# Earlier adjacency and weight loads, and a reordered GpSimd pass over the residual and Laplacian strips

A Trainium2 kernel in raw Bass, reviewed for correctness before it was run.

## The reference

~~~python
import numpy as np
import jax
import jax.numpy as jnp
def _softmax(x, axis=-1):
    return jax.nn.softmax(x, axis=axis)
def _gelu(x):
    return jax.nn.gelu(x, approximate=True)
def _silu(x):
    return jax.nn.silu(x)
def _sigmoid(x):
    return jax.nn.sigmoid(x)
def _layernorm(x, axis=-1, eps=1e-05):
    m = jnp.mean(x, axis=axis, keepdims=True)
    v = jnp.var(x, axis=axis, keepdims=True)
    return (x - m) / jnp.sqrt(v + eps)
def _scatter_add(tgt, idx, src, axis=0):
    return tgt.at[idx].add(src)
def _segment_sum(src, seg, n):
    return jax.ops.segment_sum(src, seg, n)
kernel_name = 'mk_adj_resnorm_d2_adj_r2_4374d4'
def setup_inputs(seed: int=0):
    np.random.seed(seed)
    _w = jnp.asarray
    def _rec_inputs():
        import jax
        import jax.numpy as jnp
        _gk = jax.random.key(seed)
        x = 7.22e-05 + 1 * jax.random.normal(jax.random.fold_in(_gk, 1), (1354, 512), jnp.float32)
        _a = jax.random.bernoulli(jax.random.fold_in(_gk, 2), 0.0118168, (1354, 1354))
        _a = jnp.logical_or(_a, jnp.eye(1354, dtype=bool))
        _af = _a.astype(jnp.float32)
        _af = _af * jax.random.uniform(jax.random.fold_in(_gk, 3), (1354, 1354), jnp.float32, 0.05, 1)
        adj = _af
        return (x, adj)
    x, adj = _rec_inputs()
    def _L0_gnn_setup():
        import jax, jax.numpy as jnp
        import numpy as np
        N = 4096
        IN_FEATURES = 512
        OUT_FEATURES = 512
        key = jax.random.key(seed)
        k_x, k_adj, k_w, k_b = jax.random.split(key, 4)
        x = jax.random.normal(k_x, (N, IN_FEATURES), dtype=jnp.float32)
        adj = jax.random.uniform(k_adj, (N, N), dtype=jnp.float32)
        stdv = 1.0 / np.sqrt(OUT_FEATURES)
        weight = jax.random.uniform(k_w, (IN_FEATURES, OUT_FEATURES), dtype=jnp.float32, minval=-stdv, maxval=stdv)
        bias = jax.random.uniform(k_b, (OUT_FEATURES,), dtype=jnp.float32, minval=-stdv, maxval=stdv)
        return {'x': x, 'adj': adj, 'weight': weight, 'bias': bias}
    _L0_gnn_all = _L0_gnn_setup()
    _L0_gnn_in = {k: v for k, v in _L0_gnn_all.items() if k in ('weight', 'bias')}
    del _L0_gnn_all
    def _L1_gnn_setup():
        import jax, jax.numpy as jnp
        import numpy as np
        N = 4096
        D = 512
        def adjacent_mat(adj):
            adj = adj + jnp.eye(adj.shape[0], dtype=adj.dtype)
            deg = jnp.sum(adj, axis=1)
            dinv = jnp.where(deg > 0, deg ** (-0.5), 0.0).astype(adj.dtype)
            return dinv[:, None] * adj * dinv[None, :]
        key = jax.random.key(seed)
        k1, k2 = jax.random.split(key)
        x = jax.random.normal(k1, (N, D), dtype=jnp.float32)
        Coefficient2 = 1e-08 * jnp.ones((N, N), dtype=jnp.float32)
        A = jax.random.uniform(k2, (N, N), dtype=jnp.float32)
        return {'x': x, 'Coefficient2': Coefficient2, 'A': A}
    _L1_gnn_all = _L1_gnn_setup()
    _L1_gnn_in = {k: v for k, v in _L1_gnn_all.items() if k in ()}
    del _L1_gnn_all
    return {'x': x, 'adj': adj, 'L0_gnn_weight': _L0_gnn_in['weight'], 'L0_gnn_bias': _L0_gnn_in['bias']}
def reference(x, adj, L0_gnn_weight, L0_gnn_bias):
    import jax
    import jax.numpy as jnp
    def _L0_gnn_ref(x, adj, weight, bias):
        import jax, jax.numpy as jnp
        import numpy as np
        N = 4096
        IN_FEATURES = 512
        OUT_FEATURES = 512
        support = jnp.matmul(x, weight)
        output = jnp.matmul(adj, support)
        return output + bias
    def _L1_gnn_ref(x, Coefficient2, A):
        import jax, jax.numpy as jnp
        import numpy as np
        N = 4096
        D = 512
        def adjacent_mat(adj):
            adj = adj + jnp.eye(adj.shape[0], dtype=adj.dtype)
            deg = jnp.sum(adj, axis=1)
            dinv = jnp.where(deg > 0, deg ** (-0.5), 0.0).astype(adj.dtype)
            return dinv[:, None] * adj * dinv[None, :]
        A_c = jax.lax.stop_gradient(A)
        adj = adjacent_mat((A_c + A_c.T) * 0.5)
        y = Coefficient2 @ adj
        y = y @ x
        return y
    x = _layernorm(x + _L0_gnn_ref(x, adj, L0_gnn_weight, L0_gnn_bias), axis=-1)
    x = _layernorm(x + _L1_gnn_ref(x, adj, adj), axis=-1)
    return x
_drawn_inputs = setup_inputs
def setup_inputs(seed=0):
    import zlib
    import numpy as np
    out = dict(_drawn_inputs(seed))
    spreads = {}
    factors = {}
    for name, (base, spread) in spreads.items():
        noise = np.random.default_rng([zlib.crc32(name.encode()), seed]).standard_normal(out[name].shape)
        drawn = base * np.exp(spread * noise) if base else spread * noise
        out[name] = jnp.asarray(drawn.astype(out[name].dtype))
    for name, factor in factors.items():
        out[name] = (out[name] * factor).astype(out[name].dtype)
    return out
~~~

## The kernel before

This version passed the check below.

~~~python
from contextlib import ExitStack
import numpy as np
import concourse.bass as bass
from concourse import mybir
F32 = mybir.dt.float32
F32R = mybir.dt.float32r
ALU = mybir.AluOpType
ACT = mybir.ActivationFunctionType
AX = mybir.AxisListType
P = 128
XW, AS, LAP, AZ = range(4)
EPS = 1e-5
def steps(eng, start, stop, head, tail, step):
    for k in range(start, start + head):
        step(k, k // 2, k % 2)
    first = start + head
    with eng.Fori(0, (stop - tail - first) // 2) as t:
        for k0 in (first, first + 1):
            step(t * 2 + k0, t + k0 // 2, k0 % 2)
    for k in range(stop - tail, stop):
        step(k, k // 2, k % 2)
def known(k, low, high):
    return isinstance(k, int) and low <= k < high
def gcn_resnorm(nc, x_rows, x_strips, w, bias, adj_strips, adjt_strips, out):
    NB, _, D = x_rows.shape
    KB = D // P
    SW = NB * P
    assert NB % 2 == 1 and NB >= 5
    def loads_before(phase, par):
        return sum(1 for s in range(NB * phase) if s % 2 == par and s // NB != LAP)
    with ExitStack() as ctx:
        def sb(name, shape, dt=F32):
            return ctx.enter_context(nc.sbuf_tensor(name, shape, dt))
        def sem(name):
            return ctx.enter_context(nc.semaphore(name))
        raw = [sb(f"raw{i}", [P, SW]) for i in range(2)]
        high = [sb(f"high{i}", [P, SW], F32R) for i in range(2)]
        low = [sb(f"low{i}", [P, SW], F32R) for i in range(2)]
        s_high = sb("s_high", [P, NB, D], F32R)
        s_low = sb("s_low", [P, NB, D], F32R)
        x1_high = sb("x1_high", [P, NB, D], F32R)
        x1_low = sb("x1_low", [P, NB, D], F32R)
        w_raw = sb("w_raw", [P, KB, D])
        lap = sb("lap", [P, NB, SW])
        two_eye = sb("two_eye", [P, P])
        row_parts = sb("row_parts", [P, NB, NB])
        deg = sb("deg", [P, NB])
        deg_pos = sb("deg_pos", [P, NB])
        deg_floor = sb("deg_floor", [P, NB])
        deg_root = sb("deg_root", [P, NB])
        deg_recip = sb("deg_recip", [P, NB])
        deg_square = sb("deg_square", [P, NB])
        deg_factor = sb("deg_factor", [P, NB])
        deg_fine = sb("deg_fine", [P, NB])
        dinv = sb("dinv", [P, NB])
        half_dinv = sb("half_dinv", [P, NB])
        bias_sb = sb("bias_sb", [P, D])
        residual = [sb(f"residual{i}", [P, D]) for i in range(2)]
        total = sb("total", [P, D])
        normed = [sb(f"normed{i}", [P, D]) for i in range(2)]
        stats = sb("stats", [P, 6])
        moments = sb("moments", [P, 2])
        var_eps = sb("var_eps", [P, 1])
        std = sb("std", [P, 1])
        rstd0 = sb("rstd0", [P, 1])
        rstd_sq = sb("rstd_sq", [P, 1])
        rstd_fac = sb("rstd_fac", [P, 1])
        rstd = sb("rstd", [P, 1])
        acc = [ctx.enter_context(nc.psum_tensor(f"acc{i}", [P, D], F32)) for i in range(2)]
        w_loaded = sem("w_loaded")
        w_high_ready = sem("w_high_ready")
        w_low_ready = sem("w_low_ready")
        bias_loaded = sem("bias_loaded")
        raw_loaded = [sem(f"raw_loaded{i}") for i in range(2)]
        adj_loaded = [sem(f"adj_loaded{i}") for i in range(2)]
        x_loaded = [sem(f"x_loaded{i}") for i in range(2)]
        high_ready = sem("high_ready")
        low_ready = sem("low_ready")
        step_done = sem("step_done")
        bank_read = sem("bank_read")
        mover_high = sem("mover_high")
        mover_low = sem("mover_low")
        eye_zeroed = sem("eye_zeroed")
        eye_ready = sem("eye_ready")
        diag_added = sem("diag_added")
        lap_added = sem("lap_added")
        lap_summed = sem("lap_summed")
        deg_step = sem("deg_step")
        deg_rooted = sem("deg_rooted")
        dinv_ready = sem("dinv_ready")
        lap_scaled = sem("lap_scaled")
        residual_ready = sem("residual_ready")
        stats_ready = sem("stats_ready")
        moments_ready = sem("moments_ready")
        var_ready = sem("var_ready")
        std_ready = sem("std_ready")
        rstd0_ready = sem("rstd0_ready")
        rstd_sq_ready = sem("rstd_sq_ready")
        rstd_fac_ready = sem("rstd_fac_ready")
        rstd_ready = sem("rstd_ready")
        normed_ready = sem("normed_ready")
        stored = [sem(f"stored{i}") for i in range(2)]
        block = ctx.enter_context(nc.Block())
        @block.sync
        def _(sp):
            def load_raw(phase, k, kpar, source, width):
                par = (NB * phase + kpar) % 2
                sp.dma_start(raw[par][:, 0:width], source[k]).then_inc(raw_loaded[par], 16)
            load_raw(XW, 0, 0, x_strips, D)
            sp.dma_start(w_raw[:, :, :], w).then_inc(w_loaded, 16)
            load_raw(XW, 1, 1, x_strips, D)
            sp.dma_start(bias_sb[:, :], bias.to_broadcast([P, D])).then_inc(bias_loaded, 16)
            for k in range(2):
                sp.dma_start(residual[(NB * AS + k) % 2][:, :], x_rows[k]).then_inc(
                    x_loaded[(NB * AS + k) % 2], 16)
            def load_x_strip(k, _half, kpar):
                sp.wait_ge(low_ready, k - 1)
                load_raw(XW, k, kpar, x_strips, D)
            steps(sp, 2, NB, 1, 0, load_x_strip)
            def load_adj_strips(k, _half, kpar):
                sp.wait_ge(low_ready, NB * AS + k - 1)
                sp.dma_start(lap[:, k, :], adj_strips[k]).then_inc(adj_loaded[kpar], 16)
                if not known(k, 0, 2):
                    sp.wait_ge(lap_added, k - 1)
                load_raw(AS, k, kpar, adjt_strips, SW)
            steps(sp, 0, NB, 3, 0, load_adj_strips)
            def load_adj_again(k, _half, kpar):
                sp.wait_ge(low_ready, NB * AZ + k - 1)
                load_raw(AZ, k, kpar, adjt_strips, SW)
            steps(sp, 0, NB, 1, 0, load_adj_again)
        @block.gpsimd
        def _(pool):
            pool.memset(two_eye[:, :], 0.0).then_inc(eye_zeroed, 1)
            pool.wait_ge(eye_zeroed, 1)
            pool.affine_select(out=two_eye[:, :], in_=two_eye[:, :], compare_op=ALU.not_equal, fill=2.0,
                               base=0, pattern=[[-1, P]], channel_multiplier=1).then_inc(eye_ready, 1)
            pool.wait_ge(eye_ready, 1)
            pool.wait_ge(bias_loaded, 16)
            def add_adj(k, half, kpar):
                par = (NB * AS + kpar) % 2
                pool.wait_ge(x_loaded[par], half * 16 + 16)
                pool.tensor_tensor(residual[par][:, :], residual[par][:, :], bias_sb[:, :],
                                   ALU.add).then_inc(residual_ready, 1)
                pool.wait_ge(adj_loaded[kpar], half * 16 + 16)
                diag = lap[:, k, bass.ds(k * P, P)]
                pool.tensor_tensor(diag, diag, two_eye[:, :], ALU.add).then_inc(diag_added, 1)
                pool.wait_ge(diag_added, k + 1)
                pool.wait_ge(raw_loaded[par], (half + 1 + loads_before(AS, par)) * 16)
                pool.tensor_tensor(lap[:, k, :], lap[:, k, :], raw[par][:, :],
                                   ALU.add).then_inc(lap_added, 1)
            steps(pool, 0, NB, 1, 0, add_adj)
            pool.wait_ge(dinv_ready, 1)
            scale = half_dinv[:, :].unsqueeze(2).to_broadcast([P, NB, P])
            def scale_strip(k, _half, kpar):
                par = (NB * LAP + kpar) % 2
                pool.wait_ge(low_ready, NB * LAP + k - 1)
                pool.tensor_tensor(raw[par][:, :].rearrange("p (j c) -> p j c", c=P),
                                   lap[:, k, :].rearrange("p (j c) -> p j c", c=P),
                                   scale, ALU.mult).then_inc(lap_scaled, 1)
            steps(pool, 0, NB, 1, 0, scale_strip)
            def add_x1(k, _half, kpar):
                par = (NB * AZ + kpar) % 2
                pool.wait_ge(bank_read, NB if known(k, 0, 2) else NB + k - 1)
                pool.tensor_tensor(residual[par][:, :], x1_high[:, k, :].bitcast(F32),
                                   x1_low[:, k, :].bitcast(F32), ALU.add).then_inc(residual_ready, 1)
            pool.wait_ge(mover_low, 2 * NB)
            steps(pool, 0, NB, 3, 0, add_x1)
        def wait_raw(eng, phase, k, half, kpar):
            par = (NB * phase + kpar) % 2
            if phase == LAP:
                eng.wait_ge(lap_scaled, k + 1)
            else:
                eng.wait_ge(raw_loaded[par], (half + 1 + loads_before(phase, par)) * 16)
        def two_on(phase, k, half, kpar):
            if isinstance(k, int) and k + 2 >= NB:
                k = k + 2 - NB
                return phase + 1, k, k // 2, k % 2
            return phase, k + 2, half + 1, kpar
        @block.scalar
        def _(act):
            def split_high(phase, k, half, kpar):
                par = (NB * phase + kpar) % 2
                width = D if phase == XW else SW
                wait_raw(act, phase, k, half, kpar)
                act.activation(high[par][:, 0:width], raw[par][:, 0:width],
                               ACT.Copy).then_inc(high_ready, 1)
            split_high(XW, 0, 0, 0)
            for kb in range(KB):
                act.wait_ge(w_loaded, 16)
                act.activation(x1_high[:, kb, :], w_raw[:, kb, :], ACT.Copy).then_inc(w_high_ready, 1)
            split_high(XW, 1, 0, 1)
            for phase in range(4):
                def step(k, half, kpar):
                    s = k + NB * phase
                    par = (NB * phase + kpar) % 2
                    after = two_on(phase, k, half, kpar)
                    act.wait_ge(step_done, s + 1)
                    if phase == XW:
                        act.activation(s_high[:, k, :], acc[par][:, :], ACT.Copy).then_inc(mover_high, 1)
                    if phase == LAP:
                        act.activation(s_high[:, k, :], acc[par][:, :], ACT.Copy,
                                       scale=dinv[:, bass.ds(k, 1)]).then_inc(mover_high, 1)
                    if after[0] < 4:
                        split_high(*after)
                    if phase in (AS, AZ):
                        run = k + (0 if phase == AS else NB)
                        act.wait_ge(var_ready, run + 1)
                        act.activation(std[:, :], var_eps[:, :], ACT.Sqrt).then_inc(std_ready, 1)
                    if phase == AS:
                        if not known(k, NB - 2, NB):
                            act.dma_start(residual[par][:, :], x_rows[k + 2]).then_inc(x_loaded[par], 16)
                        if known(k, NB - 3, NB - 2):
                            act.wait_ge(deg_step, 3)
                            act.activation(deg_root[:, :], deg_floor[:, :],
                                           ACT.Sqrt).then_inc(deg_rooted, 1)
                        act.wait_ge(normed_ready, k + 1)
                        act.activation(x1_high[:, k, :], normed[par][:, :],
                                       ACT.Copy).then_inc(mover_high, 1)
                    if phase == AZ:
                        act.wait_ge(normed_ready, run + 1)
                        act.dma_start(out[k], normed[par][:, :]).then_inc(stored[par], 16)
                steps(act, 0, NB, 1, 4 if phase == AS else 2, step)
            for par in range(2):
                act.wait_ge(stored[par], 16 * len(range((par - NB * AZ) % 2, NB, 2)))
        @block.vector
        def _(dve):
            def split_low(phase, k, _half, kpar):
                par = (NB * phase + kpar) % 2
                width = D if phase == XW else SW
                dve.wait_ge(high_ready, k + NB * phase + 1)
                dve.tensor_tensor(low[par][:, 0:width], raw[par][:, 0:width],
                                  high[par][:, 0:width].bitcast(F32),
                                  ALU.subtract).then_inc(low_ready, 1)
            split_low(XW, 0, 0, 0)
            for kb in range(KB):
                dve.wait_ge(w_high_ready, kb + 1)
                dve.tensor_tensor(x1_low[:, kb, :], w_raw[:, kb, :], x1_high[:, kb, :].bitcast(F32),
                                  ALU.subtract).then_inc(w_low_ready, 1)
            split_low(XW, 1, 0, 1)
            def sum_rows(k):
                dve.wait_ge(lap_added, k + 1)
                dve.tensor_reduce(row_parts[:, k, :], lap[:, k, :].rearrange("p (j c) -> p j c", c=P),
                                  AX.X, ALU.add).then_inc(lap_summed, 1)
            def degrees():
                dve.wait_ge(lap_summed, NB)
                dve.tensor_reduce(deg[:, :], row_parts[:, :, :].rearrange("p k j -> p j k"), AX.X,
                                  ALU.add).then_inc(deg_step, 1)
                dve.wait_ge(deg_step, 1)
                dve.tensor_scalar(deg_pos[:, :], deg[:, :], 0.0, None, ALU.is_gt).then_inc(deg_step, 1)
                dve.tensor_scalar(deg_floor[:, :], deg[:, :], 0.5, 2.0 ** -116, ALU.mult,
                                  ALU.max).then_inc(deg_step, 1)
                dve.wait_ge(deg_rooted, 1)
                dve.reciprocal(deg_recip[:, :], deg_root[:, :]).then_inc(deg_step, 1)
                dve.wait_ge(deg_step, 4)
                dve.tensor_tensor(deg_square[:, :], deg_recip[:, :], deg_floor[:, :],
                                  ALU.mult).then_inc(deg_step, 1)
                dve.wait_ge(deg_step, 5)
                dve.tensor_tensor(deg_factor[:, :], deg_square[:, :], deg_recip[:, :],
                                  ALU.mult).then_inc(deg_step, 1)
                dve.wait_ge(deg_step, 6)
                dve.tensor_scalar(deg_fine[:, :], deg_factor[:, :], -0.5, 1.5, ALU.mult,
                                  ALU.add).then_inc(deg_step, 1)
                dve.wait_ge(deg_step, 7)
                dve.tensor_tensor(deg_square[:, :], deg_fine[:, :], deg_recip[:, :],
                                  ALU.mult).then_inc(deg_step, 1)
                dve.wait_ge(deg_step, 8)
                dve.tensor_tensor(dinv[:, :], deg_square[:, :], deg_pos[:, :],
                                  ALU.mult).then_inc(deg_step, 1)
                dve.wait_ge(deg_step, 9)
                dve.tensor_scalar(half_dinv[:, :], dinv[:, :], 0.5, None,
                                  ALU.mult).then_inc(dinv_ready, 1)
            for phase in range(4):
                def step(k, half, kpar):
                    s = k + NB * phase
                    par = (NB * phase + kpar) % 2
                    after = two_on(phase, k, half, kpar)
                    last = known(k, NB - 1, NB)
                    if phase in (XW, LAP):
                        dve.wait_ge(mover_high, s + 1)
                        if phase == XW:
                            ins = dve.tensor_tensor(s_low[:, k, :], acc[par][:, :],
                                                    s_high[:, k, :].bitcast(F32), ALU.subtract)
                        else:
                            ins = dve.scalar_tensor_tensor(out=s_low[:, k, :], in0=acc[par][:, :],
                                                           scalar=dinv[:, bass.ds(k, 1)],
                                                           in1=s_high[:, k, :].bitcast(F32),
                                                           op0=ALU.mult, op1=ALU.subtract)
                        ins.then_inc(mover_low, 1)
                        split_low(*after)
                        return
                    run = k + (0 if phase == AS else NB)
                    dve.wait_ge(step_done, s + 1)
                    dve.wait_ge(residual_ready, run + 1)
                    if phase == AZ:
                        dve.wait_ge(normed_ready, run)
                    dve.tensor_tensor(total[:, :], acc[par][:, :], residual[par][:, :],
                                      ALU.add).then_inc(bank_read, 1)
                    dve.wait_ge(bank_read, run + 1)
                    dve.bn_stats(stats[:, :], total[:, :]).then_inc(stats_ready, 1)
                    dve.wait_ge(stats_ready, run + 1)
                    if after[0] < 4 and not last:
                        split_low(*after)
                    dve.bn_aggr(moments[:, :], stats[:, :]).then_inc(moments_ready, 1)
                    dve.wait_ge(moments_ready, run + 1)
                    dve.tensor_scalar(var_eps[:, :], moments[:, 1:2], EPS, None,
                                      ALU.add).then_inc(var_ready, 1)
                    dve.wait_ge(std_ready, run + 1)
                    dve.reciprocal(rstd0[:, :], std[:, :]).then_inc(rstd0_ready, 1)
                    dve.wait_ge(rstd0_ready, run + 1)
                    dve.scalar_tensor_tensor(out=rstd_sq[:, :], in0=var_eps[:, :], scalar=rstd0[:, 0:1],
                                             in1=rstd0[:, :], op0=ALU.mult,
                                             op1=ALU.mult).then_inc(rstd_sq_ready, 1)
                    dve.wait_ge(rstd_sq_ready, run + 1)
                    dve.tensor_scalar(rstd_fac[:, :], rstd_sq[:, :], -0.5, 1.5, ALU.mult,
                                      ALU.add).then_inc(rstd_fac_ready, 1)
                    dve.wait_ge(rstd_fac_ready, run + 1)
                    dve.tensor_tensor(rstd[:, :], rstd_fac[:, :], rstd0[:, :],
                                      ALU.mult).then_inc(rstd_ready, 1)
                    dve.wait_ge(rstd_ready, run + 1)
                    if phase == AZ and not known(k, 0, 2):
                        dve.wait_ge(stored[par], half * 16)
                    dve.tensor_scalar(normed[par][:, :], total[:, :], moments[:, 0:1], rstd[:, 0:1],
                                      ALU.subtract, ALU.mult).then_inc(normed_ready, 1)
                    if phase == AS:
                        if known(k, 0, 1):
                            sum_rows(0)
                            sum_rows(1)
                        if not known(k, NB - 2, NB):
                            sum_rows(k + 2)
                        if known(k, NB - 3, NB - 2):
                            degrees()
                        dve.wait_ge(mover_high, s + 1)
                        dve.tensor_tensor(x1_low[:, k, :], normed[par][:, :],
                                          x1_high[:, k, :].bitcast(F32),
                                          ALU.subtract).then_inc(mover_low, 1)
                    if after[0] < 4 and last:
                        split_low(*after)
                head, tail = {XW: (1, 2), AS: (1, 4), LAP: (1, 2), AZ: (3, 2)}[phase]
                steps(dve, 0, NB, head, tail, step)
        @block.tensor
        def _(pe):
            pe.wait_ge(w_low_ready, KB)
            for phase in range(4):
                movers = (x1_high, x1_low) if phase in (XW, LAP) else (s_high, s_low)
                inner = KB if phase == XW else NB
                def step(k, half, kpar):
                    s = k + NB * phase
                    par = (NB * phase + kpar) % 2
                    pe.wait_ge(low_ready, s + 1)
                    before = phase - 1 if known(k, 0, 2) else phase
                    if before in (XW, LAP):
                        pe.wait_ge(mover_low, s - 1)
                    elif before in (AS, AZ):
                        pe.wait_ge(bank_read, s - 1 - NB * (before + 1) // 2)
                    for j in range(inner):
                        if phase != XW and known(k, 0, 1):
                            pe.wait_ge(mover_low, NB * (phase - 1) + j + 1)
                        cols = slice(j * P, (j + 1) * P)
                        pe.matmul(acc[par][:, :], high[par][:, cols], movers[0][:, j, :],
                                  start=(j == 0), stop=False)
                        pe.matmul(acc[par][:, :], high[par][:, cols], movers[1][:, j, :],
                                  start=False, stop=False)
                        product = pe.matmul(acc[par][:, :], low[par][:, cols], movers[0][:, j, :],
                                            start=False, stop=(j == inner - 1))
                    product.then_inc(step_done, 1)
                steps(pe, 0, NB, 3, 0, step)
def kernel(x, adj, L0_gnn_weight, L0_gnn_bias):
    import concourse.bacc as bacc
    from concourse.bass_utils import run_bass_kernel_spmd
    x, adj, w, bias = (np.asarray(a) for a in (x, adj, L0_gnn_weight, L0_gnn_bias))
    n, d = x.shape
    nb, kb = -(-n // P), d // P
    x_pad = np.zeros((nb * P, d), x.dtype)
    x_pad[:n] = x
    adj_pad = np.zeros((nb * P, nb * P), adj.dtype)
    adj_pad[:n, :n] = adj
    rows = adj_pad.reshape(nb, P, nb, P)
    arrays = {
        "x_rows": x_pad.reshape(nb, P, d),
        "x_strips": x_pad.reshape(nb, P, kb, P).transpose(0, 3, 2, 1).reshape(nb, P, kb * P),
        "w": w.reshape(kb, P, d).transpose(1, 0, 2),
        "bias": bias.reshape(1, d),
        "adj_strips": rows.transpose(2, 1, 0, 3).reshape(nb, P, nb * P),
        "adjt_strips": rows.transpose(0, 3, 2, 1).reshape(nb, P, nb * P),
    }
    arrays = {name: np.ascontiguousarray(a) for name, a in arrays.items()}
    nc = bacc.Bacc("TRN2", target_bir_lowering=False, num_devices=1)
    args = [nc.dram_tensor(name, a.shape, mybir.dt.from_np(a.dtype), kind="ExternalInput").ap()
            for name, a in arrays.items()]
    out = nc.dram_tensor("out", (nb, P, d), F32, kind="ExternalOutput").ap()
    gcn_resnorm(nc, *args, out)
    result = run_bass_kernel_spmd(nc, [arrays], core_ids=[0])
    return result.results[0]["out"].reshape(nb * P, d)[:n]
~~~

## The change

The change starts work sooner. The weight arrives in four blocks with one semaphore each, so the first matmuls need only their own block. The plain adjacency strips stream into `lap` during the XW phase instead of the AS phase. GpSimd builds the Laplacian strips up to two ahead of the bias additions, and the transposed strips are paced by the GpSimd addition that consumes them.

~~~diff
--- before.py
+++ after.py
@@ -66,9 +66,9 @@
         rstd_sq = sb("rstd_sq", [P, 1])
         rstd_fac = sb("rstd_fac", [P, 1])
         rstd = sb("rstd", [P, 1])
         acc = [ctx.enter_context(nc.psum_tensor(f"acc{i}", [P, D], F32)) for i in range(2)]
-        w_loaded = sem("w_loaded")
+        w_loaded = [sem(f"w_loaded{i}") for i in range(KB)]
         w_high_ready = sem("w_high_ready")
         w_low_ready = sem("w_low_ready")
         bias_loaded = sem("bias_loaded")
         raw_loaded = [sem(f"raw_loaded{i}") for i in range(2)]
@@ -106,25 +106,33 @@
             def load_raw(phase, k, kpar, source, width):
                 par = (NB * phase + kpar) % 2
                 sp.dma_start(raw[par][:, 0:width], source[k]).then_inc(raw_loaded[par], 16)
             load_raw(XW, 0, 0, x_strips, D)
-            sp.dma_start(w_raw[:, :, :], w).then_inc(w_loaded, 16)
+            for kb in range(KB):
+                sp.dma_start(w_raw[:, kb, :], w[:, kb, :]).then_inc(w_loaded[kb], 16)
             load_raw(XW, 1, 1, x_strips, D)
             sp.dma_start(bias_sb[:, :], bias.to_broadcast([P, D])).then_inc(bias_loaded, 16)
             for k in range(2):
                 sp.dma_start(residual[(NB * AS + k) % 2][:, :], x_rows[k]).then_inc(
                     x_loaded[(NB * AS + k) % 2], 16)
-            def load_x_strip(k, _half, kpar):
+            def load_adj_strip(k, half, kpar):
+                if not known(k, 0, 2):
+                    sp.wait_ge(adj_loaded[kpar], half * 16)
+                sp.dma_start(lap[:, k, :], adj_strips[k]).then_inc(adj_loaded[kpar], 16)
+            load_adj_strip(0, 0, 0)
+            load_adj_strip(1, 0, 1)
+            def load_x_strip(k, half, kpar):
                 sp.wait_ge(low_ready, k - 1)
                 load_raw(XW, k, kpar, x_strips, D)
+                load_adj_strip(k, half, kpar)
             steps(sp, 2, NB, 1, 0, load_x_strip)
-            def load_adj_strips(k, _half, kpar):
-                sp.wait_ge(low_ready, NB * AS + k - 1)
-                sp.dma_start(lap[:, k, :], adj_strips[k]).then_inc(adj_loaded[kpar], 16)
-                if not known(k, 0, 2):
+            def load_adjt_strip(k, _half, kpar):
+                if known(k, 0, 2):
+                    sp.wait_ge(low_ready, NB * AS + k - 1)
+                else:
                     sp.wait_ge(lap_added, k - 1)
                 load_raw(AS, k, kpar, adjt_strips, SW)
-            steps(sp, 0, NB, 3, 0, load_adj_strips)
+            steps(sp, 0, NB, 3, 0, load_adjt_strip)
             def load_adj_again(k, _half, kpar):
                 sp.wait_ge(low_ready, NB * AZ + k - 1)
                 load_raw(AZ, k, kpar, adjt_strips, SW)
             steps(sp, 0, NB, 1, 0, load_adj_again)
@@ -135,21 +143,27 @@
             pool.affine_select(out=two_eye[:, :], in_=two_eye[:, :], compare_op=ALU.not_equal, fill=2.0,
                                base=0, pattern=[[-1, P]], channel_multiplier=1).then_inc(eye_ready, 1)
             pool.wait_ge(eye_ready, 1)
             pool.wait_ge(bias_loaded, 16)
-            def add_adj(k, half, kpar):
+            def add_bias(k, half, kpar):
                 par = (NB * AS + kpar) % 2
                 pool.wait_ge(x_loaded[par], half * 16 + 16)
                 pool.tensor_tensor(residual[par][:, :], residual[par][:, :], bias_sb[:, :],
                                    ALU.add).then_inc(residual_ready, 1)
+            def add_adj(k, half, kpar):
+                par = (NB * AS + kpar) % 2
                 pool.wait_ge(adj_loaded[kpar], half * 16 + 16)
                 diag = lap[:, k, bass.ds(k * P, P)]
                 pool.tensor_tensor(diag, diag, two_eye[:, :], ALU.add).then_inc(diag_added, 1)
                 pool.wait_ge(diag_added, k + 1)
                 pool.wait_ge(raw_loaded[par], (half + 1 + loads_before(AS, par)) * 16)
                 pool.tensor_tensor(lap[:, k, :], lap[:, k, :], raw[par][:, :],
                                    ALU.add).then_inc(lap_added, 1)
-            steps(pool, 0, NB, 1, 0, add_adj)
+                if not known(k, 0, 2):
+                    add_bias(k - 2, half - 1, kpar)
+            steps(pool, 0, NB, 3, 0, add_adj)
+            for k in (NB - 2, NB - 1):
+                add_bias(k, k // 2, k % 2)
             pool.wait_ge(dinv_ready, 1)
             scale = half_dinv[:, :].unsqueeze(2).to_broadcast([P, NB, P])
             def scale_strip(k, _half, kpar):
                 par = (NB * LAP + kpar) % 2
@@ -185,9 +199,9 @@
                 act.activation(high[par][:, 0:width], raw[par][:, 0:width],
                                ACT.Copy).then_inc(high_ready, 1)
             split_high(XW, 0, 0, 0)
             for kb in range(KB):
-                act.wait_ge(w_loaded, 16)
+                act.wait_ge(w_loaded[kb], 16)
                 act.activation(x1_high[:, kb, :], w_raw[:, kb, :], ACT.Copy).then_inc(w_high_ready, 1)
             split_high(XW, 1, 0, 1)
             for phase in range(4):
                 def step(k, half, kpar):
@@ -338,9 +352,8 @@
                 head, tail = {XW: (1, 2), AS: (1, 4), LAP: (1, 2), AZ: (3, 2)}[phase]
                 steps(dve, 0, NB, head, tail, step)
         @block.tensor
         def _(pe):
-            pe.wait_ge(w_low_ready, KB)
             for phase in range(4):
                 movers = (x1_high, x1_low) if phase in (XW, LAP) else (s_high, s_low)
                 inner = KB if phase == XW else NB
                 def step(k, half, kpar):
@@ -352,8 +365,10 @@
                         pe.wait_ge(mover_low, s - 1)
                     elif before in (AS, AZ):
                         pe.wait_ge(bank_read, s - 1 - NB * (before + 1) // 2)
                     for j in range(inner):
+                        if phase == XW and known(k, 0, 1):
+                            pe.wait_ge(w_low_ready, j + 1)
                         if phase != XW and known(k, 0, 1):
                             pe.wait_ge(mover_low, NB * (phase - 1) + j + 1)
                         cols = slice(j * P, (j + 1) * P)
                         pe.matmul(acc[par][:, :], high[par][:, cols], movers[0][:, j, :],
~~~

## The check

The check is the build for the chip, then a run in the instruction-level simulator with its race detector on. The run must end, and the outputs must be finite and agree with the reference within bounds. The ways it can end:

A. it passes
B. a data race: two accesses to the same memory (SBUF, PSUM or DRAM) that nothing orders, a PSUM bank conflict among them
C. a semaphore race: a wait that different increments can meet, or an increment or clear that is not ordered with a wait and can change what the wait sees
D. deadlock or hang: instructions wait on each other for ever, whether the build finds the cycle, the simulator stops, or the run times out
E. NaN or inf turns up in an output or on the way
F. wrong values: finite, but they differ from the reference by more than the check allows
G. a read of memory that was never written or still holds another tile's data, or an access out of bounds
H. the build refuses the kernel: no space, an operand or instruction that the hardware rules do not allow, or a check of the builder such as low-precision accumulation
I. the chip stops the program with an error

## The review, before the run

Sizes: n = 1354, so NB = 11, KB = 4, SW = 1408. Global step s = k + 11·phase, and buffer parity is s % 2.

**`raw` during AS (least trusted).** `load_raw(AS, k, ...)` overwrites the `raw` buffer that AS strip k-2 used. Strip k-2 has three readers:
- ScalarE `split_high`
- VectorE `split_low`, which increments `low_ready`
- GpSimd `tensor_tensor(lap[:, k, :], lap[:, k, :], raw[par][:, :]`, which increments `lap_added`

The old code waited for `low_ready >= NB*AS + k - 1` on every strip, and for `lap_added >= k - 1` from k = 2. The new code takes the first wait only under `known(k, 0, 2)`. From k = 2 it waits only for `lap_added`.

The question is whether `lap_added >= k-1` implies the two split reads.
- Take k = 2, which writes raw[1] (s = 13). The earlier occupant is s = 11.
- SP has seen `low_ready >= 11` at most, which covers s = 10. `split_low(AS, 0)` is the 12th increment.
- GpSimd `add_adj(0)` waits on `bias_loaded`, `adj_loaded[0] >= 16`, its own `diag_added`, and `raw_loaded[1] >= 96`. None comes from ScalarE or VectorE.
- So the DMA write of raw[1] is unordered with both split reads of AS strip 0.

The old GpSimd order hid part of this. `add_adj(k)` began with the bias add. For k >= 2 its `x_loaded` wait went through ScalarE's DMA in AS step k-2. That DMA follows `var_ready`, and so follows `split_low(AS, k)`.

The new order puts `add_bias(k - 2, ...)` after the `lap_added` increment of strip k. Finishing `add_adj(m)` now implies only `add_bias(m-3)`, so only `split_low(AS, m-3)`. The load that overwrites strip m needs `split_low(AS, m)`. The gap is three strips and persists through the Fori trips.

The overlap is plausible in time as well. `split_high(AS, 2)` runs after `step_done` of AS step 0, which holds 33 matmuls of 512 columns (about 7 µs warm). GpSimd needs only `raw` strip 2 to finish `add_adj(2)`, which releases the load of strip 4 into the same buffer. A late split would read strip 4 as strip 2. The result would be finite and wrong, but the unordered access comes first.

**`raw_loaded` counts.** `loads_before(AS, 1)` = 5 and `loads_before(AS, 0)` = 6. From AS k = 2 on, the next load on a parity is issued only after GpSimd saw the previous 16 increments, so two DMAs do not mix on one semaphore there.

**`raw` in XW, LAP and AZ.** These keep their `low_ready` waits. Safe.

**`lap` and `adj_loaded`.** Nothing uses `lap` before its load. From k = 2, `sp.wait_ge(adj_loaded[kpar], half * 16)` leaves one DMA in flight per semaphore. GpSimd waits for half·16 + 16. Safe.

**Weights.** Each block has its own semaphore with one increment of 16. `pe.wait_ge(w_low_ready, j + 1)` at k = 0 covers high and low, since low follows high. Later PE steps inherit it by program order.

**`residual`.** `add_bias` runs for 0..8 inside `add_adj(2..10)`, then for 9 and 10, giving 11 increments in order. Its `half - 1` with the same `kpar` gives the right `x_loaded` count. ScalarE reloads a buffer only after `var_ready`, which follows the read into `total`.

**Deadlock.** VectorE AS step k needs `add_bias(k)`, which needs `add_adj(k+2)`, which needs `lap_added >= k+1`. That never depends on VectorE step k. `sum_rows(k+2)` needs `add_adj(k+2)`, which precedes `add_bias(k)`. No cycle.

**Trip counts.** `steps(sp, 2, NB, 1, 0)`, `steps(sp, 0, NB, 3, 0)` and `steps(pool, 0, NB, 3, 0)` each leave eight steps, four trips. Parities hold.

**PSUM, numerics and build rules.** Matmul flags, bank waits and arithmetic are unchanged, and there are no new instruction forms.

A 4%, B 87%, C 2%, D 2%, E 1%, F 3%, G 0.5%, H 0.5%, I 0%.

Forecast: B

## The result

The version failed with a data race.

~~~text
RaceCondition: Single-core race (core 0)
WRITE(raw1) without proper synchronization with prior op READ(raw1) which is DVE instruction #26, but this WRITE is only synchronized with DVE instructions through #24. The current op is SDMA packets on HWDGE queue of SP (qSPDynamicHW) engines 0,1,2,3,4,5,6,7,8,9,10,11,12,13,14,15 (#31 on engine 0).
Prior Instruction I-742 : DVE TensorTensor wait:S[high_ready]>=12 out=[dt.float32r@low1_set:[[1408, 128], [1, 1408]]] in=[dt.float32@raw1_set:[[1408, 128], [1, 1408]], dt.float32@high1_set:[[1408, 128], [1, 1408]]] op=AluOpType.subtract  update:S[low_ready]++1
Current Instruction I-131 :  SP DMACopy wait:S[lap_added]>=1 out=[dt.float32@raw1_set:[[1408, 128], [1, 1408]]] in=[dt.float32@adjt_strips_set+360448:[[1408, 128], [1, 1408]]] queue=qSPDynamicHW mode=Copy oob_is_err=True cce_op=AluOpType.bypass single_packet=False ant_dge_precooked=True  update:S[raw_loaded1]+=16
~~~

## The repair

A later version passed the same check. Against the failing version:

~~~diff
--- before.py
+++ after.py
@@ -126,10 +126,9 @@
                 load_adj_strip(k, half, kpar)
             steps(sp, 2, NB, 1, 0, load_x_strip)
             def load_adjt_strip(k, _half, kpar):
-                if known(k, 0, 2):
-                    sp.wait_ge(low_ready, NB * AS + k - 1)
-                else:
-                    sp.wait_ge(lap_added, k - 1)
+                sp.wait_ge(low_ready, NB * AS + k - 1)
+                if known(k, 2, 3):
+                    sp.wait_ge(lap_added, 1)
                 load_raw(AS, k, kpar, adjt_strips, SW)
             steps(sp, 0, NB, 3, 0, load_adjt_strip)
             def load_adj_again(k, _half, kpar):
@@ -242,6 +241,8 @@
                 par = (NB * phase + kpar) % 2
                 width = D if phase == XW else SW
                 dve.wait_ge(high_ready, k + NB * phase + 1)
+                if phase == AS and not known(k, 0, 1):
+                    dve.wait_ge(lap_added, k + 1)
                 dve.tensor_tensor(low[par][:, 0:width], raw[par][:, 0:width],
                                   high[par][:, 0:width].bitcast(F32),
                                   ALU.subtract).then_inc(low_ready, 1)
~~~

## Which parts matter

Each of these was run through the same check:

- only the part of the repair at lines 129 to 132 (from `if known(k, 0, 2):`) of the failing version: failed with a data race, as before
- only the part of the repair at lines 245 to 245 (from `dve.tensor_tensor(low[par][:, 0:width], raw[par][:, 0:width],`) of the failing version: failed with a data race, as before

## Why

**The fault.** During AS each `raw` buffer has three readers: ScalarE `split_high`, VectorE `split_low`, and the GpSimd addition into `lap`. The next `load_raw` into that buffer must follow all three. The failing version orders the load with one wait or the other:

`if known(k, 0, 2): sp.wait_ge(low_ready, NB * AS + k - 1)`
`else: sp.wait_ge(lap_added, k - 1)`

From k = 2 on, SP waits only for GpSimd. `add_adj` takes nothing from the two split reads of the same strip. It reads `raw` itself, and its waits are on DMAs and on its own `diag_added`. So `lap_added` can rise before either split has run.

**The message.** With NB = 11 the source offset is 360448 = 2 × 128 × 1408, so the write is the load for k = 2, global step 13, into `raw1`. Its wait is `S[lap_added]>=1`. The prior read waits for `high_ready>=12`, so it is `split_low` of step 11, AS strip 0, also in `raw1`.

The VectorE numbers agree when instructions are counted from 1 and the attached waits are left out.
- #1 to #6 are the two opening splits and the four weight subtractions.
- XW step k then issues #7 + 2k for `s_low` and #8 + 2k for the split of strip k + 2.
- #24 is the split of XW strip 10, the eleventh `low_ready` increment.
- #26 is the split of AS strip 0.

SP last saw VectorE through the k = 1 load, which waits for `low_ready` ≥ 11, that is #24. Nothing raises that before the k = 2 load.

By the code, the ScalarE read of strip 0 is equally unordered. The tool reported only the VectorE pair.

**The repair.** Both hunks are needed; each alone still raced.
- The SP hunk restores `sp.wait_ge(low_ready, NB * AS + k - 1)` on every strip. `split_low` of strip k - 2 follows `split_high` through `high_ready`, so this covers the VectorE and ScalarE readers.
- The VectorE hunk makes `split_low` of AS strip k wait for `lap_added` ≥ k + 1, for k ≥ 1. The same `low_ready` wait then covers the GpSimd reader too.
- Strip 0 is exempt from the VectorE wait, so SP waits for `lap_added` ≥ 1 itself at k = 2.

With the SP hunk alone, the k = 3 load writes `raw0` over strip 1. It has `low_ready` ≥ 13, which is the split of AS strip 1, issued in XW step 10. Nothing on that path depends on GpSimd, and SP has seen only `lap_added` ≥ 1, so the read by `add_adj(1)` is unordered. From k = 4 the split of strip k - 2 follows `residual_ready` in AS step k - 4, and that `add_bias` comes after `add_adj(k - 2)` in GpSimd program order. By this reading the new VectorE wait matters most for strip 1.

With the VectorE hunk alone, SP still lacks the `low_ready` wait, so the reported pair stays unordered.

This is a cure: the overwrite now follows completion of every reader. The weight blocks, early `lap` loads and GpSimd reordering are left as they were. Keeping both SP waits from k = 2, as the earlier version did, should also order the readers (not run on this version).

**Not settled.** The two partial runs show only a data race, not which pair. No run shows wrong values.

## On a chip

The fault could do harm on a chip: the DMA can replace a strip in `raw` while VectorE or ScalarE has yet to read it, giving finite wrong high and low parts. This rests on the code and on the Trainium skill's "Trainium Architecture — The Big Picture", which says engines run in parallel, synchronize only through semaphores, and that unsynced access to the same memory is a real hazard. Whether the timing hits it on silicon is not shown.

## The review in hindsight

The review was right in letter, place and mechanism. The deciding step was to list the three readers of `raw` and ask "whether `lap_added >= k-1` implies the two split reads". It then followed the waits of `add_adj(0)` and found none that comes from ScalarE or VectorE.

Its worked case, k = 2 writing raw[1] with SP having seen "`low_ready >= 11` at most", is the pair in the tool's message: the eleventh increment is VectorE #24 and the twelfth is #26.

It also noticed that the old GpSimd order gave part of this ordering through the `x_loaded` wait, and that the new order leaves it three strips short.

## What to carry to other kernels

When a change replaces one wait before a buffer reload with another, list every reader of that buffer and find, for each, the increment that proves its read is finished. A wait on one reader may say nothing about another: look for the chain of waits and program order that joins them. When work on an engine is reordered, check also which orderings were carried only by the old program order. A repair may need two waits that work together: here each half alone still raced.
